# A change to a kernel

A Trainium2 kernel in raw Bass. Each change is traced through the code before it is run; then its result is given, and at the end why.

## The inputs

The reference program's inputs, by name, type and shape:

~~~text
x: float32 [32, 32, 256]
ctx_1024: float32 [32, 257, 256]
mask_BxSxS_ik0: int32 [32, 32, 32]
mask_BxS2_if0: int32 [32, 257]
L0_xattn_Wq1: float32 [256, 512]
L0_xattn_Wk1: float32 [256, 512]
L0_xattn_Wv1: float32 [256, 512]
L0_xattn_Wk2: float32 [256, 512]
L0_xattn_Wv2: float32 [256, 512]
L0_xattn_Wo: float32 [512, 256]
L0_xattn_bo: float32 [256]
L0_attn_Wq: float32 [256, 256]
L0_attn_bq: float32 [256]
L0_attn_Wk: float32 [256, 256]
L0_attn_bk: float32 [256]
L0_attn_Wv: float32 [256, 256]
L0_attn_bv: float32 [256]
L0_attn_Wg: float32 [256, 256]
L0_attn_bg: float32 [256]
L0_attn_gamma: float32 [16]
L0_ffn_gate_w: float32 [8, 256]
L0_ffn_gate_b: float32 [8]
L0_ffn_w1: float32 [8, 256, 1024]
L0_ffn_b1: float32 [8, 1024]
L0_ffn_w2: float32 [8, 1024, 256]
L0_ffn_b2: float32 [8, 256]
L0_ffn_sw1: float32 [256, 1024]
L0_ffn_sb1: float32 [1024]
L0_ffn_sw2: float32 [1024, 256]
L0_ffn_sb2: float32 [256]
L1_xattn_sa_w: float32 [6, 4, 256, 256]
L1_xattn_sa_b: float32 [6, 4, 256]
L1_xattn_ca_w: float32 [6, 4, 256, 256]
L1_xattn_ca_b: float32 [6, 4, 256]
L1_xattn_ln_g: float32 [6, 3, 256]
L1_xattn_ln_b: float32 [6, 3, 256]
L1_xattn_w1: float32 [6, 256, 1024]
L1_xattn_b1: float32 [6, 1024]
L1_xattn_w2: float32 [6, 1024, 256]
L1_xattn_b2: float32 [6, 256]
L1_attn_Wqkv: float32 [256, 768]
L1_attn_Wo: float32 [256, 256]
L1_attn_bo: float32 [256]
L1_ffn_g1: float32 [256]
L1_ffn_be1: float32 [256]
L1_ffn_mix_w: float32 [256, 256]
L1_ffn_mix_b: float32 [256]
L1_ffn_g2: float32 [256]
L1_ffn_be2: float32 [256]
L1_ffn_router_w: float32 [256, 8]
L1_ffn_w1: float32 [8, 256, 1024]
L1_ffn_b1: float32 [8, 1024]
L1_ffn_w2: float32 [8, 1024, 256]
L1_ffn_b2: float32 [8, 256]
L2_xattn_Wk: float32 [256, 256]
L2_xattn_bk: float32 [256]
L2_xattn_Wv: float32 [256, 256]
L2_xattn_bv: float32 [256]
L2_xattn_Wq: float32 [256, 256]
L2_xattn_bq: float32 [256]
L2_xattn_Woff: float32 [80, 256]
L2_xattn_boff: float32 [80]
L2_xattn_Wo: float32 [256, 256]
L2_xattn_bo: float32 [256]
L2_attn_proj_mat: float32 [16, 128]
L2_attn_Wq: float32 [256, 256]
L2_attn_bq: float32 [256]
L2_attn_Wk: float32 [256, 256]
L2_attn_bk: float32 [256]
L2_attn_Wv: float32 [256, 256]
L2_attn_bv: float32 [256]
L2_attn_Wo: float32 [256, 256]
L2_attn_bo: float32 [256]
L2_ffn_w_gate: int32 [768, 256]
L2_ffn_w_up: int32 [768, 256]
L2_ffn_w_down: int32 [256, 768]
L3_xattn_Wq: float32 [256, 256]
L3_xattn_bq: float32 [256]
L3_xattn_Wkv: float32 [512, 256]
L3_xattn_bkv: float32 [512]
L3_xattn_q_gamma: float32 [16]
L3_xattn_q_beta: float32 [16]
L3_xattn_k_gamma: float32 [16]
L3_xattn_k_beta: float32 [16]
L3_xattn_Wproj: float32 [256, 256]
L3_xattn_bproj: float32 [256]
L3_attn_a_logit: float32 [256]
L3_attn_W_dx: float32 [272, 256]
L3_attn_b_dx: float32 [256]
L3_attn_W_x: float32 [272, 256]
L3_attn_b_x: float32 [256]
L3_attn_W_gx: float32 [256, 256]
L3_attn_b_gx: float32 [256]
L3_attn_W_ga: float32 [256, 256]
L3_attn_b_ga: float32 [256]
L3_attn_W_o: float32 [256, 256]
L3_attn_b_o: float32 [256]
L3_ffn_Wq: float32 [256, 256]
L3_ffn_bq: float32 [256]
L3_ffn_Wk: float32 [256, 256]
L3_ffn_bk: float32 [256]
L3_ffn_Wv: float32 [256, 256]
L3_ffn_bv: float32 [256]
L3_ffn_Wp: float32 [256, 256]
L3_ffn_bp: float32 [256]
L3_ffn_Wr: float32 [15, 256]
L3_ffn_br: float32 [15]
L3_ffn_Ws: float32 [2, 256]
L3_ffn_bs: float32 [2]
L3_ffn_temperature: float32 [16, 1, 1]
L3_ffn_query_embedding: float32 [16, 1, 16]
~~~

## The kernel

This version passes the check below. Parts that the changes do not touch are left out, as marked.

~~~python
from contextlib import ExitStack
import numpy as np
import concourse.bass as bass
from concourse import mybir
F32 = mybir.dt.float32
I32 = mybir.dt.int32
ALU = mybir.AluOpType
ACT = mybir.ActivationFunctionType
AX = mybir.AxisListType
P = 128
NB = 32
LQ = 32
LK = 257
D = 256
DC = D // P
GB = P // LQ
NG = NB // GB
# ... lines 18 to 120 left out
    def link(ins, behind=0):
        count[0] += 1
        ins.then_inc(sem, 1)
        if count[0] > behind:
            eng.wait_ge(sem, count[0] - behind)
# ... lines 126 to 133 left out
def power(E, pool, s, n, out, x, add, exponent="minus_half"):
    pool.wait_ge(s["var_ready"], n + 1)
    E.nc.gpsimd.tensor_scalar(out, x, add, None, ALU.add).then_inc(s["added_eps"], 1)
    pool.wait_ge(s["added_eps"], n + 1)
    e = E.c(exponent)[:, 0:out.free_size()]
    if len(out.shape) == 3:
        e = e.unsqueeze(2)
    E.nc.gpsimd.tensor_tensor(out, out, e, ALU.pow).then_inc(s["power_ready"], 1)
# ... lines 142 to 145 left out
    E.nc.all_engine_barrier(sem_only=True)
def send_for(E, name, pairs):
    if name not in E.loads:
        E.loads[name] = (E.st.enter_context(E.nc.semaphore(f"{name}_weights")), len(pairs))
# ... lines 150 to 164 left out
def joint_attention(E, tag, wq, wkT, wv, wo, own_w, rows, ctx_rows, value_weights, send_later):
# ... lines 166 to 176 left out
    for it in range(T + 3):
# ... lines 178 to 188 left out
    with ExitStack() as st:
        s, handles = signals(st, nc, tag, "n_ready job_done evac_dve evac_act scores_done max_ready exp_done transposed copied_dve copied_act "
                             "pv_done heads_ready turned attn_copied x_done ctx0 ctx1 rows0 rows1 rows2 zeroed dve_step var_ready added_eps power_ready")
        def sb(name, shape):
            return st.enter_context(nc.sbuf_tensor(f"{tag}_{name}", shape, F32))
        n_sb, stats, nT, ytmp = sb("n", [P, D]), sb("stats", [P, 9]), sb("nT", [P, DC, P]), sb("ytmp", [P, D])
# ... lines 195 to 201 left out
        def wait_evacuated(eng, n):
            eng.wait_ge(s["evac_" + jobs[n][2]], evacuated[n])
        def live(K):
            return REST + dh * (K % 2), dh * (1 - K % 2)
        with nc.Block(no_gpsimd_drain=True) as block:
# ... lines 207 to 223 left out
            def _(pe):
# ... lines 225 to 230 left out
                def job(kind, arg):
# ... lines 232 to 277 left out
                def scores(K):
                    g, j = K // GB, K % GB
                    for t in range(2):
                        wait_evacuated(pe, number["QK", (g, 1, t)])
                    wait_evacuated(pe, number["k1", g])
                    await_context(g)
                    if K:
                        pe.wait_ge(s["exp_done"], 2 * K)
                    for i in range(M):
                        for t in range(2):
                            half = slice(dh * t, dh * (t + 1))
                            mm(ps[LQ * i:LQ * (i + 1), SCORE + t, 0:LQ], qT[half, g % 2, i, LQ * j:LQ * (j + 1)], KT[half, g % 2, j, i], start=True, stop=True)
                    for t in range(2):
                        for c in range(DC):
                            last = mm(ps[:, SCORE + t, LQ:KS], QK[:, g % 2, c, t, j], E.ctx[:, g % 2, c, j * LK:(j + 1) * LK], start=c == 0, stop=c == DC - 1)
                    last.then_inc(s["scores_done"], 1)
# ... lines 294 to 346 left out
            def _(dve):
# ... lines 348 to 353 left out
                def take(kind, arg):
                    n = number[kind, arg]
                    dve.wait_ge(s["job_done"], n + 1)
                    o = bank(n)
                    if kind == "q":
                        last = v.tensor_scalar(qT[:, arg % 2].rearrange("p m t -> p (m t)"), o, 0.125, None, ALU.mult)
                    elif kind == "QK":
                        g, c, t = arg
                        last = v.tensor_copy(QK[:, g % 2, c, t].rearrange("p j (i q) -> p j i q", i=M), o.rearrange("p (i j q) -> p j i q", i=M, j=GB))
                    elif kind == "PC":
                        last = v.tensor_copy(PC[:, arg % 2].rearrange("p c t x -> p (c t x)"), o)
                    elif kind == "rest":
                        if arg < 3:
                            dve.wait_ge(s["zeroed"], 3)
                        else:
                            dve.wait_ge(s["pv_done"], 2 * (arg - 3) + 2)
                        v.tensor_copy(rest[0:REST, arg % 3], o[0:REST])
                        last = v.tensor_copy(rest[dh:dh + REST, arg % 3], o[dh:dh + REST])
                    elif kind == "y":
                        dve.wait_ge(value_weights[0], 16 * value_weights[1])
                        v.tensor_tensor(ytmp[:], o[:, 0:D], rows["bo"], ALU.add).then_inc(s["evac_dve"], 1)
                        dve.wait_ge(s["evac_dve"], evacuated[n])
                        v.tensor_tensor(E.x[:, arg], ytmp[:], E.x[:, arg], ALU.add).then_inc(s["x_done"], 1)
                        dve.wait_ge(s["x_done"], arg + 1)
                        return
                    last.then_inc(s["evac_dve"], 1)
# ... lines 380 to 426 left out
            def _(act):
                a = nc.scalar.activation
                def take(kind, arg):
                    n = number[kind, arg]
                    act.wait_ge(s["job_done"], n + 1)
                    o = bank(n)
                    if kind == "n":
                        if arg:
                            act.wait_ge(s["job_done"], number["rest", 2 * arg - 1] + 1)
                        last = nc.scalar.copy(nT[:].rearrange("p c t -> p (c t)"), o[:, 0:D])
                    elif kind == "k1":
                        if arg >= 2:
                            act.wait_ge(s["scores_done"], GB * (arg - 1))
                        last = nc.scalar.copy(KT[:, arg % 2], o.rearrange("p (m j q) -> p j m q", m=M, j=GB))
                    elif kind == "QK":
                        g, c, t = arg
                        last = nc.scalar.copy(QK[:, g % 2, c, t].rearrange("p j (i q) -> p j i q", i=M), o.rearrange("p (i j q) -> p j i q", i=M, j=GB))
                    last.then_inc(s["evac_act"], 1)
# ... lines 445 to 454 left out
                def copy_transposed(K):
                    act.wait_ge(s["transposed"], K + 1)
                    if K >= 2:
                        act.wait_ge(s["pv_done"], K - 1)
                    nc.scalar.copy(pT[:, K % 2, 0].rearrange("p c t -> p (c t)"), ps[:, TURN, 0:3 * P]).then_inc(s["copied_act"], 1)
                def copy_turned(K):
                    g, j = K // GB, K % GB
                    act.wait_ge(s["turned"], K + 1)
# ... lines 463 to 477 left out
def context_attention(E, tag, wq, wk, wv, wo, rows, bq, bk, norm, last_v):
    nc, ps = E.nc, E.ps
    U = DC * GB
    KC = 2
    KW = KC * P
# ... lines 483 to 490 left out
    for it in its:
# ... lines 492 to 497 left out
        for job in placed:
# ... lines 499 to 502 left out
    for job in jobs:
        seen[job[3]] += 1
        evacuated.append(("evac_" + job[3], seen[job[3]]))
    with ExitStack() as st:
# ... lines 507 to 509 left out
        def sb(name, shape):
            return st.enter_context(nc.sbuf_tensor(f"{tag}_{name}", shape, F32))
        n_sb, stats, nT, qT = sb("n", [P, D]), sb("stats", [P, 9]), sb("nT", [P, DC, P]), sb("qT", [P, DC, P])
        qblk = sb("qblk", [P, 2, DC, GB, 2 * LQ])
        KT, V = sb("KT", [P, 2, DC, GB * KW]), sb("V", [P, 2, GB, KC, D])
# ... lines 515 to 520 left out
        sq, rstd = sb("sq", [P, 2, DC, 2 * KW]), sb("rstd", [P, DC, 2 * KW])
        last_k, last_r, less_last = sb("last_k", [P, DC, NB]), sb("last_r", [P, DC, NB]), sb("less_last", [P, DC, NB])
        def need_evacuated(eng, tile, kind, arg=None):
            name, n = evacuated[at[tile, kind, arg]]
            eng.wait_ge(s[name], n)
        def need_job(eng, tile, kind, arg=None):
            eng.wait_ge(s["job_done"], at[tile, kind, arg] + 1)
        def need(eng, name, n):
            if n > 0:
                eng.wait_ge(s[name], n)
        with nc.Block(no_gpsimd_drain=True) as blk:
# ... lines 532 to 535 left out
                        need_job(sp, tile - 2, "V", GB - 1)
# ... lines 537 to 540 left out
            def _(pe):
                mm, tr = nc.tensor.matmul, nc.tensor.transpose
                def job(n, tile, kind, arg, e):
# ... lines 544 to 588 left out
                def scores(K):
                    tile, cc, j = K // U, K % U // GB, K % GB
                    if K % U == 0:
                        need_evacuated(pe, tile, "qvar")
                        pe.wait_ge(s["keys_ready"], (tile + 1) * 2)
                    need(pe, "exp_done", 2 * K)
                    for a in range(2):
                        for r in (0, 2, 1, 3):
                            rows, half = slice(32 * r, 32 * (r + 1)), slice(64 * (r % 2), 64 * (r % 2 + 1))
                            last = mm(ps[half, r // 2, a * KW:(a + 1) * KW], qblk[rows, tile % 2, cc, j + a], KT[rows, tile % 2, cc, (j + a) * KW:(j + a + 1) * KW], start=True, stop=True)
                    last.then_inc(s["scores_done"], 1)
# ... lines 600 to 607 left out
                def values(K):
# ... lines 609 to 615 left out
                        need_evacuated(pe, tile, "V", GB - 1)
# ... lines 617 to 619 left out
                    last.then_inc(s["pv_done"], 1)
# ... lines 621 to 641 left out
            def _(dve):
# ... lines 643 to 652 left out
                def take(n, tile, kind, arg, e):
# ... lines 654 to 675 left out
                            need(dve, "pv_done", (tile - 1) * U)
# ... lines 677 to 716 left out
                def own_heads(half):
                    tile, cc = half // DC, half % DC
                    dve.wait_ge(s["pv_done"], (half + 1) * GB)
# ... lines 720 to 724 left out
                    own, last_share = blend[:, 0], blend[:, 1]
# ... lines 726 to 730 left out
                    v.tensor_tensor(at, own, last_share, ALU.add).then_inc(s["heads_ready"], 1)
# ... lines 732 to 752 left out
            def _(act):
                a = nc.scalar.activation
                def take(n, tile, kind, arg, e):
# ... lines 756 to 763 left out
                    if kind == "kvar":
# ... lines 765 to 767 left out
                        a(rstd[:, m], o, ACT.Ln, scale=1.0 / 16, bias=E.c("eps5")).then_inc(s["evac_act"], 1)
                        if m == DC - 1:
                            need_evacuated(act, tile, "kvar", arg)
                            a(rstd[:], rstd[:], ACT.Exp, scale=-0.5).then_inc(s["rstd_ready"], 1)
# ... lines 772 to 809 left out
                for it in its:
                    early = 0
                    if 0 <= it - 2 < UNITS:
                        K = it - 2
                        act.wait_ge(s["transposed"], K + 1)
                        need(act, "pv_done", K - 3)
                        nc.scalar.copy(pT[:, K % 4].rearrange("p t c x -> p (t c x)"), ps[:, TURN]).then_inc(s["copied"], 1)
                    if 0 <= it < UNITS and it % 2 == 0:
                        for b in by_unit[it][0:1]:
                            take(*b)
                        early = 1
                        exponentials(it)
                    for b in by_unit[it][early:]:
                        take(*b)
# ... lines 824 to 826 left out
def self_attention(E, tag, w, bq=None, bk=None, rope=None, unit_norm=False, query_scale=None, decay=None, bv_row=None, gate_row=None,
                   bv_cols=None, bo=None, heads_gate=None):
    nc, ps = E.nc, E.ps
    SC, VAL, RING, RB = 0, 2, 6, 2
    wq, wk, wv, wo = w
    gated = gate_row is not None
    norms = unit_norm or query_scale is not None
# ... lines 834 to 840 stand in the diff
    number = {j: i for i, j in enumerate(jobs)}
    evacuated = []
    seen = {"dve": 0, "act": 0}
    for kind, _ in jobs:
        seen[engine_of[kind]] += 1
# ... lines 846 to 856 stand in the diff
        attn, attnT = sb("attn", [2, D]), sb("attnT", [2, DC, P])
        gate = sb("gate", [3, D]) if gated else None
        if heads_gate is not None:
            y_all, share, best = sb("y_all", [NG, D + 17]), sb("share", [6, GB]), sb("best", [GB, 8])
# ... lines 861 to 863 left out
        def wait_evacuated(eng, kind, tile):
            name, n = evacuated[number[kind, tile]]
            eng.wait_ge(s[name], n)
# ... lines 867 to 873 stand in the diff
            @block.tensor
            def _(pe):
                mm, tr = nc.tensor.matmul, nc.tensor.transpose
                def job(kind, g):
# ... lines 878 to 885 left out
                    elif kind == "qk":
# ... lines 887 to 894 left out
                    elif kind == "gate":
                        for c in range(DC):
                            last = mm(o[:, 0:D], nT[:, g % 2, c], wo[:, c], start=c == 0, stop=c == DC - 1)
                    elif kind == "rot":
                        wait_evacuated(pe, "qk", g)
                        last = mm(o, E.c(rope), qk[:, g % 2].rearrange("p a b -> p (a b)"), start=True, stop=True)
# ... lines 901 to 904 left out
                def scores(g):
                    pe.wait_ge(s["qblk_ready"], g + 1)
                    if g:
                        pe.wait_ge(s["shifted" if decay is None else "pT_ready"], g)
                    for c in range(DC):
                        for j in range(GB):
                            for r in (0, 2, 1, 3):
                                rows = slice(32 * r, 32 * (r + 1))
                                last = mm(ps[64 * (r % 2):64 * (r % 2 + 1), SC + r // 2, (GB * c + j) * LQ:(GB * c + j + 1) * LQ], qblk[rows, g % 2, c, j],
                                          qk[rows, g % 2, 2 + c, LQ * j:LQ * (j + 1)], start=True, stop=True)
                    last.then_inc(s["scores_done"], 1)
                def values(g):
                    pe.wait_ge(s["pT_ready"], g + 1)
                    wait_spread(pe, g)
                    if g:
                        pe.wait_ge(s["attn_ready" if gated else "y_taken"], g)
                    for c in range(DC):
                        for t in range(2):
                            for turn in range(4):
                                for b in range(4):
                                    j, h = (b + turn) % 4, 8 * c + 4 * t + b
                                    rows, at = slice(LQ * b, LQ * (b + 1)), (8 * t + GB * c + j) * LQ
                                    last = mm(ps[LQ * j:LQ * (j + 1), VAL + b, (2 * c + t) * 16:(2 * c + t + 1) * 16], pT[rows, g % 2, at:at + LQ],
                                              V[rows, g % 3, j, 16 * h:16 * (h + 1)], start=True, stop=True)
                    last.then_inc(s["pv_done"], 1)
                def turned(g):
                    pe.wait_ge(s["attn_ready"], g + 1)
                    for c in range(DC):
                        last = tr(ps[:, VAL, P + c * P:P + (c + 1) * P], attn[:, g % 2, c * P:(c + 1) * P], E.c("ident"))
                    last.then_inc(s["turned"], 1)
                def output(g):
                    pe.wait_ge(s["attnT_ready"], g + 1)
                    for c in range(DC):
                        last = mm(ps[:, VAL + 1, P:P + D], attnT[:, g % 2, c], wo[:, c], start=c == 0, stop=c == DC - 1)
                    if heads_gate is not None:
                        for c in range(DC):
                            last = mm(ps[:, VAL + 1, P + D:P + D + 17], attnT[:, g % 2, c], E.small("Wrs")[:, c], start=c == 0, stop=c == DC - 1)
                    last.then_inc(s["y_ready"], 1)
                job("n", 0)
# ... lines 944 to 965 stand in the diff
            def _(dve):
                v = nc.vector
                link = chain(dve, s["dve_step"])
                def statistics(g):
                    link(v.bn_stats(stats[:, g, 0:6], E.x[:, g]))
                    v.bn_aggr(stats[:, g, 6:8], stats[:, g, 0:6]).then_inc(s["var_ready"], 1)
                def normalise(g):
                    dve.wait_ge(s["power_ready"], g + 1)
# ... lines 974 to 976 left out
                def shift(g):
                    dve.wait_ge(s["scores_done"], g + 1)
                    both = ps[:, SC:SC + 2, 0:8 * LQ].rearrange("p t (a k) -> p t a k", k=LQ)
                    if decay is not None:
                        for t in range(2):
                            last = v.tensor_tensor(probs[:, g % 2, t].rearrange("p (c j) k -> p c j k", c=DC), both[:, t].rearrange("p (c j) k -> p c j k", c=DC),
                                                   decay[:, t].unsqueeze(2).to_broadcast([P, DC, GB, LQ]), ALU.mult)
                        link(last)
                        if g >= 2:
                            dve.wait_ge(s["pv_done"], g - 1)
                        v.transpose(pT[:, g % 2], probs[:, g % 2].rearrange("p t a k -> p (t a k)")).then_inc(s["pT_ready"], 1)
                        return
                    link(v.tensor_reduce(top[:], both, AX.X, ALU.max))
                    v.tensor_tensor(probs[:, g % 2], both, top[:].unsqueeze(3).to_broadcast([P, 2, 8, LQ]), ALU.subtract).then_inc(s["shifted"], 1)
                def divide(g):
# ... lines 992 to 995 left out
                    if g >= 2:
                        dve.wait_ge(s["pv_done"], g - 1)
                    v.transpose(pT[:, g % 2], probs[:, g % 2].rearrange("p t a k -> p (t a k)")).then_inc(s["pT_ready"], 1)
# ... lines 999 to 1013 stand in the diff
                        wait_evacuated(dve, "qk", g)
                    v.tensor_tensor(tmp[:, 0:norm_cols], q2, q2, ALU.mult).then_inc(s["squared"], 1)
# ... lines 1016 to 1021 stand in the diff
                            link(v.tensor_scalar(qk[:, g % 2, m], qk[:, g % 2, m], query_scale[0][:, m:m + 1], query_scale[1][:, m:m + 1], ALU.add, ALU.mult))
                def two_heads(g):
                    for m in range(DC):
                        last = v.tensor_tensor(qblk[:, g % 2, m].rearrange("p j (h q) -> p j h q", h=2), qk[:, g % 2, m].rearrange("p (j q) -> p j q", j=GB).unsqueeze(2).to_broadcast([P, GB, 2, LQ]),
                                               E.c("qmask32").unsqueeze(1).unsqueeze(3).to_broadcast([P, GB, 2, LQ]), ALU.mult)
                    last.then_inc(s["qblk_ready"], 1)
                def gate_input(g):
                    wait_job(dve, "gate", g)
                    v.tensor_tensor(gate[:, g % 3], bank(number["gate", g])[:, 0:D], gate_row, ALU.add).then_inc(s["evac_dve"], 1)
                def gated_sum(g):
                    dve.wait_ge(s["pv_done"], g + 1)
                    dve.wait_ge(s["gate_ready"], g + 1)
                    heads = "p (a b d) -> p b a d"
                    v.tensor_tensor(attn[:, g % 2].rearrange(heads, a=4, b=4), ps[:, VAL:VAL + 4, 0:64].rearrange("p b (a d) -> p b a d", d=16),
                                    gate[:, g % 3].rearrange(heads, a=4, b=4), ALU.mult).then_inc(s["attn_ready"], 1)
                    dve.wait_ge(s["attn_ready"], g + 1)
                    link(v.tensor_tensor(E.x[:, g], E.x[:, g], attn[:, g % 2], ALU.add))
                def take_output(g):
                    dve.wait_ge(s["y_ready"], g + 1)
                    y = attn[:, g % 2]
                    v.tensor_tensor(y, ps[:, VAL + 1, P:P + D], bo, ALU.add).then_inc(s["y_taken"], 1)
                    dve.wait_ge(s["y_taken"], g + 1)
                    link(v.tensor_tensor(E.x[:, g], E.x[:, g], y, ALU.add))
                def gate_heads(i):
                    logits = y_all[:, GB * i:GB * (i + 1), D:D + 17]
                    dve.wait_ge(s["y_taken"], GB * (i + 1))
                    link(v.tensor_tensor(logits, logits, heads_gate.unsqueeze(1).to_broadcast([P, GB, 17]), ALU.add))
# ... lines 1049 to 1051 left out
                    for lo, hi, k in parts:
                        last = v.tensor_tensor(logits[:, :, lo:hi], logits[:, :, lo:hi], share[:, k].unsqueeze(2).to_broadcast([P, GB, hi - lo]), ALU.subtract)
                        last.then_inc(s["scored"], 1)
                    dve.wait_ge(s["gate_exp"], i + 1)
# ... lines 1056 to 1070 left out
                        link(v.tensor_tensor(E.x[:, GB * i + g], E.x[:, GB * i + g], y, ALU.add))
                statistics(0)
                statistics(1)
                normalise(0)
# ... lines 1075 to 1082 stand in the diff
                        gate_heads((it - 3) // GB)
                    if tile_in(it) and bv_row is not None:
                        take_values(it)
                    if tile_in(it) and rope:
# ... lines 1087 to 1092 stand in the diff
                        divide(it - 1)
                    if tile_in(it - 2) and gated:
                        gated_sum(it - 2)
                    if tile_in(it + 2):
                        normalise(it + 2)
                    if tile_in(it + 3):
                        statistics(it + 3)
# ... lines 1100 to 1119 stand in the diff
                def take(kind, g):
                    if engine_of[kind] != "act":
                        return
                    o = bank(number[kind, g])
                    wait_job(act, kind, g)
                    if kind == "n":
                        last = nc.scalar.copy(nT[:, g % 2].rearrange("p c t -> p (c t)"), o[:, 0:D])
                    elif kind == "qk":
                        if g >= 2:
                            act.wait_ge(s["scores_done"], g - 1)
                        if bq is None:
                            last = nc.scalar.copy(qk[:, g % 2].rearrange("p a b -> p (a b)"), o)
                        else:
                            for i in range(4):
                                b = (bq, bk)[i // 2]
# ... lines 1135 to 1141 stand in the diff
                            act.wait_ge(s["qblk_ready"], g)
                        a(rstd[:, 0:norm_cols], o[:, 0:norm_cols], ACT.Ln, bias=E.c("eps6" if unit_norm else "zero")).then_inc(s["evac_act"], 1)
                        wait_evacuated(act, "norm", g)
                        a(rstd[:, 0:norm_cols], rstd[:, 0:norm_cols], ACT.Exp, scale=-0.5).then_inc(s["rstd_ready"], 1)
                        return
                    last.then_inc(s["evac_act"], 1)
# ... lines 1148 to 1151 left out
                def heads(g):
                    act.wait_ge(s["pv_done"], g + 1)
                    if g >= 2 and heads_gate is None:
                        act.wait_ge(s["y_taken"], g - 1)
                    nc.scalar.copy(attn[:, g % 2].rearrange("p (a b d) -> p b a d", a=4, b=4), ps[:, VAL:VAL + 4, 0:64].rearrange("p b (a d) -> p b a d", d=16)).then_inc(s["attn_ready"], 1)
                def turned(g):
                    act.wait_ge(s["turned"], g + 1)
                    if g >= 2:
                        act.wait_ge(s["y_ready"], g - 1)
                    for c in range(DC):
                        o = ps[:, VAL, P + c * P:P + (c + 1) * P]
                        last = nc.scalar.copy(attnT[:, g % 2, c], o) if bv_cols is None else a(attnT[:, g % 2, c], o, ACT.Identity, bias=bv_cols[:, c:c + 1])
                    last.then_inc(s["attnT_ready"], 1)
                def keep_output(g):
                    act.wait_ge(s["y_ready"], g + 1)
                    nc.scalar.copy(y_all[:, g], ps[:, VAL + 1, P:P + D + 17]).then_inc(s["y_taken"], 1)
                def exponentiate_odds(i):
                    act.wait_ge(s["scored"], 2 * (i + 1))
                    a(odds[:], y_all[:, GB * i:GB * (i + 1), D:D + 17], ACT.Exp).then_inc(s["gate_exp"], 1)
                if norms:
                    nc.scalar.preload_act_table_set("natural_log_exp_and_others")
                take("n", 0)
                for it in range(NG + 3):
                    if tile_in(it):
# ... lines 1176 to 1198 stand in the diff
    HALVES = [range(0, NG // 2), range(NG // 2, NG)]
    with ExitStack() as st:
        s, handles = signals(st, nc, tag, "n_ready nT_psum nT_ready dve_step var_ready added_eps power_ready")
        n_sb = st.enter_context(nc.sbuf_tensor(f"{tag}_n8", [P, NG, D], F32))
        stats = st.enter_context(nc.sbuf_tensor(f"{tag}_stats", [P, NG, 9], F32))
        with nc.Block(no_gpsimd_drain=True) as block:
# ... lines 1205 to 1212 left out
            def _(pool):
                for i, tiles in enumerate(HALVES):
                    power(E, pool, s, i, stats[:, tiles[0]:tiles[-1] + 1, 8:9], stats[:, tiles[0]:tiles[-1] + 1, 7:8], 1e-5)
# ... lines 1216 to 1221 left out
            def _(dve):
                v = nc.vector
                link = chain(dve, s["dve_step"])
                for tiles in HALVES:
# ... lines 1226 to 1230 left out
                    last.then_inc(s["var_ready"], 1)
                for i, tiles in enumerate(HALVES):
                    dve.wait_ge(s["power_ready"], i + 1)
# ... lines 1234 to 1236 left out
def mlp_block(E, s, bufs, nT, steps, chunks, func, glu=False, loads=(), norm=None):
# ... lines 1238 to 1242 left out
    with nc.Block(no_gpsimd_drain=True) as block:
# ... lines 1244 to 1304 left out
        def _(dve):
            v = nc.vector
            link = chain(dve, s["dve_step"])
            def add(i):
# ... lines 1309 to 1317 left out
                if norm:
# ... lines 1319 to 1329 left out
                    last.then_inc(s["var_ready"], 1)
                    dve.wait_ge(s["power_ready"], i + 1)
# ... lines 1332 to 1351 left out
def expert_layer(E, tag, w12, b1, func, gating, pre=None, shared=None, behind=None, norm_to=None):
# ... lines 1353 to 1357 left out
    TURNS, MIXED, LOGITS, RANKS, COMB, Y = ([0, 1] if pre else [0, 1, 2, 3]), [2, 3, 6, 7], 4, 5, 4, 6
# ... lines 1359 to 1366 left out
    with ExitStack() as st:
# ... lines 1368 to 1370 left out
        def sb(name, shape, dt=F32, rows=P):
            return st.enter_context(nc.sbuf_tensor(f"{tag}_{name}", [rows] + shape, dt))
        n_sb, nT, stats = sb("n8", [NG, D]), sb("nT", [DC, NG * P]), sb("stats", [NG, 9])
# ... lines 1374 to 1386 left out
        with nc.Block(no_gpsimd_drain=True) as block:
            @block.sync
            def _(sp):
# ... lines 1390 to 1402 left out
                for b in range(NBLK + 2):
# ... lines 1404 to 1414 left out
                    if b >= 2:
                        sp.wait_ge(s["y_ready"], b - 1)
# ... lines 1417 to 1422 left out
            def _(pe):
                mm, tr = nc.tensor.matmul, nc.tensor.transpose
                def turn_rows(kind, g):
# ... lines 1426 to 1431 left out
                    last.then_inc(s["turned"], 1)
# ... lines 1433 to 1495 left out
                def down(n):
# ... lines 1497 to 1503 left out
                    if n >= 2:
                        pe.wait_ge(*((s["y_ready"], n - 2 - T + 1) if n - 2 >= T else (s["added"], n - 1)))
# ... lines 1506 to 1546 left out
            def _(pool):
                made = 0
                def norm(tiles):
# ... lines 1550 to 1731 left out
                        v.tensor_copy(y[:, b % 2], ps[:, Y + (n - 1) % 2, 0:D]).then_inc(s["y_ready"], 1)
# ... lines 1733 to 1783 left out
def decoder_layers(E, A):
    nc, ps = E.nc, E.ps
    KC = 2
    VC = GB * KC
    KW = KC * P
# ... lines 1789 to 1814 left out
    with ExitStack() as st:
# ... lines 1816 to 1818 left out
        def sb(name, shape):
            return st.enter_context(nc.sbuf_tensor(f"layers_{name}", [P] + shape, F32))
        nT, qT, qblk = sb("nT", [DC, P]), sb("qT", [DC, P]), sb("qblk", [2, DC, GB, 2 * LQ])
        KT, V = sb("KT", [2, DC, GB * KW]), sb("V", [2, VC, D])
# ... lines 1823 to 1832 left out
        stats = {k: sb(f"stats_{k}", [9]) for k in ("ca", "sa", "dm")}
# ... lines 1834 to 1849 left out
        for job in jobs:
# ... lines 1851 to 1853 left out
        for n, job in enumerate(jobs):
# ... lines 1855 to 1860 left out
        def need_evacuated(eng, pos, kind, arg=None):
            name, n = evacuated[at[pos, kind, arg]]
            eng.wait_ge(s[name], n)
        def need_job(eng, pos, kind, arg=None):
# ... lines 1865 to 1875 left out
        with nc.Block(no_gpsimd_drain=True) as blk:
# ... lines 1877 to 1912 left out
            def _(pe):
                mm, tr = nc.tensor.matmul, nc.tensor.transpose
                def job(n, step, u, kind, arg, engine):
# ... lines 1916 to 1996 left out
                def scores(k, pos, cc, j):
                    tile = pos % NG
                    if k % U == 0:
                        pe.wait_ge(s["qblk_ready"], pos + 1)
                        need_evacuated(pe, pos, "K", (DC - 1, 1))
                    need(pe, "exp_done", 2 * k)
                    for a in range(2):
                        for r in (0, 2, 1, 3):
                            rows, half = slice(32 * r, 32 * (r + 1)), slice(64 * (r % 2), 64 * (r % 2 + 1))
                            last = mm(ps[half, r // 2, a * KW:(a + 1) * KW], qblk[rows, tile % 2, cc, j + a], KT[rows, tile % 2, cc, (j + a) * KW:(j + a + 1) * KW], start=True, stop=True)
                    last.then_inc(s["scores_done"], 1)
# ... lines 2008 to 2041 left out
            def _(dve):
                v = nc.vector
                link = chain(dve, s["dve_step"])
                norms = [0]
# ... lines 2046 to 2061 left out
                def take(n, step, u, kind, arg, engine):
# ... lines 2063 to 2085 left out
                    else:
                        norm = {"Y": "ca", "S7": "sa", "D3": "dm"}[kind]
# ... lines 2088 to 2103 left out
                def own_heads(k, pos, cc, j):
# ... lines 2105 to 2110 left out
                    own, last_share = blend[:, 0], blend[:, 1]
# ... lines 2112 to 2172 left out
            def _(act):
                a = nc.scalar.activation
                def take(n, step, u, kind, arg, engine):
# ... lines 2176 to 2296 left out
NS = NK * LQ
def sampled_attention(E, A, pack, bo):
# ... lines 2299 to 2313 left out
    for it in range(last_step + 1):
# ... lines 2315 to 2332 left out
    with ExitStack() as st:
# ... lines 2334 to 2336 left out
        def sb(name, shape, dt=F32):
            return st.enter_context(nc.sbuf_tensor(f"l2x_{name}", shape, dt))
        mask_ints, mask = sb("mask_ints", [NB, LK], I32), sb("mask", [NB, LK])
        count, diag, length, inverse = sb("count", [NB, 1]), sb("diag", [NB, NB]), sb("length", [P, NB]), sb("inverse", [P, NB])
        n_sb, stats, nT, ytmp = sb("n", [P, D]), sb("stats", [P, 9]), sb("nT", [P, DC, P]), sb("ytmp", [P, D])
        loc, turns, ix = sb("loc", [80, P]), sb("turns", [80, P]), sb("ix", [80, 2, 2, P])
        edge, own = sb("edge", [P, 2, NS]), sb("own", [P, 4, NB])
# ... lines 2344 to 2357 left out
        def wait_evacuated(eng, n):
            eng.wait_ge(s["evac_" + jobs[n][2]], evacuated[n])
        with nc.Block(no_gpsimd_drain=True) as blk:
# ... lines 2361 to 2411 left out
            def _(pe):
# ... lines 2413 to 2437 left out
                def job(kind, arg):
# ... lines 2439 to 2489 left out
            def _(dve):
# ... lines 2491 to 2502 left out
                def take(kind, g):
                    dve.wait_ge(s["job_done"], number[kind, g] + 1)
                    return bank(number[kind, g])
# ... lines 2506 to 2553 left out
                    v.tensor_tensor(e3, e3, top[:].unsqueeze(1).to_broadcast([P, NK, LQ]), ALU.add).then_inc(s["scored"], 1)
# ... lines 2555 to 2569 left out
                    v.tensor_reduce(attnT[:, g % 2, :, LQ * j:LQ * (j + 1)], av.rearrange("p (g k q) -> p g q k", g=4, k=NK), AX.X, ALU.add).then_inc(s["attn_ready"], 1)
# ... lines 2571 to 2645 left out
            def _(act):
# ... lines 2647 to 2655 left out
                def take(kind, arg):
                    n = number[kind, arg]
                    act.wait_ge(s["job_done"], n + 1)
                    if kind == "n":
                        dst, src = nT[:].rearrange("p c t -> p (c t)"), bank(n)[:, 0:D]
                    else:
                        K, c = arg
                        if K >= NKV:
                            act.wait_ge(s["skv_done"], K - NKV + 1)
                        dst, src = KV[:, K % NKV, c], bank(n)
                    nc.scalar.copy(dst, src).then_inc(s["evac_act"], 1)
# ... lines 2667 to 2740 left out
def fourier_attention(E, w, rows, bq, bk, proj):
# ... lines 2742 to 2748 left out
    with ExitStack() as st:
        s, handles = signals(st, nc, "four", "n_ready nT_psum nT_ready qk_psum qk_ready v_psum v_ready p_done turns_ready rounded frac_ready sin_ready abs_ready cos_ready "
                             "scores_done masked o_done o_ready oT_psum oT_ready y_ready x_done dve_step var_ready added_eps power_ready")
        def sb(name, shape):
            return st.enter_context(nc.sbuf_tensor(f"four_{name}", [P] + shape, F32))
        n_sb, stats, nT = sb("n", [2, D]), sb("stats", [NG, 9]), sb("nT", [DC, P])
        qk, v_sb = sb("qk", [2, 4, P]), sb("v", [2, D])
        turns, frac, rnd = sb("turns", [2, 1024]), sb("frac", [2, 1024]), sb("rnd", [1024])
        sin, cos, sc, o_sb, oT, ytmp = sb("sin", [2, 1024]), sb("cos", [2, 1024]), sb("sc", [2, 4, P]), sb("o", [D]), sb("oT", [DC, P]), sb("ytmp", [D])
        half_pi = sb("half_pi", [1])
        fill(E, "four", [(half_pi[:], float(np.pi / 2))])
        with nc.Block(no_gpsimd_drain=True) as block:
            @block.tensor
            def _(pe):
# ... lines 2763 to 2794 left out
                def scores(hc):
                    pe.wait_ge(s["sin_ready"], hc + 1)
                    pe.wait_ge(s["cos_ready"], hc + 1)
                    if hc >= 2:
                        pe.wait_ge(s["masked"], hc - 1)
                    for a in range(4):
                        for i, f in enumerate((cos, sin)):
                            last = mm(ps[:, 4 + hc % 2, a * P:(a + 1) * P], f[:, hc % 2, 512 + a * P:512 + (a + 1) * P], f[:, hc % 2, a * P:(a + 1) * P], start=i == 0, stop=i == 1)
                    last.then_inc(s["scores_done"], 1)
# ... lines 2804 to 2822 left out
                def output(g):
# ... lines 2824 to 2826 left out
                    last.then_inc(s["y_ready"], 1)
# ... lines 2828 to 2853 left out
            def _(dve):
                v = nc.vector
                link = chain(dve, s["dve_step"])
                def statistics(g):
                    link(v.bn_stats(stats[:, g, 0:6], E.x[:, g]))
                    v.bn_aggr(stats[:, g, 6:8], stats[:, g, 0:6]).then_inc(s["var_ready"], 1)
                def normalise(g):
                    dve.wait_ge(s["power_ready"], g + 1)
# ... lines 2862 to 2882 left out
                def output(g):
                    dve.wait_ge(s["y_ready"], g + 1)
# ... lines 2885 to 2912 left out
            def _(act):
# ... lines 2914 to 2938 left out
                for k in range(ALL):
# ... lines 2940 to 2945 left out
                    a(cos[:, k % 2], turns[:, k % 2], ACT.Sin, scale=-TURN, bias=half_pi[:]).then_inc(s["cos_ready"], 1)
# ... lines 2947 to 2959 left out
def gated_mlp(E, w_ints, up, down):
    nc = E.nc
    HC = HID // P
    with ExitStack() as st:
        s, handles = signals(st, nc, "glu", MLP_SIGNALS)
        t, pre = signals(st, nc, "deq", "scaled")
        nT = st.enter_context(nc.sbuf_tensor("glu_nT", [P, DC, NG * P], F32))
# ... lines 2967 to 2977 left out
        mlp_block(E, s, (hid, sil), nT, steps, HC, None, glu=True)
        end_round(nc, handles)
def gated_recurrence(E, w, rows):
# ... lines 2981 to 2984 left out
    with ExitStack() as st:
        def sb(name, shape):
            return st.enter_context(nc.sbuf_tensor(f"rec_{name}", [P] + shape, F32))
# ... lines 2988 to 2993 left out
        with nc.Block(no_gpsimd_drain=True) as block:
            @block.tensor
            def _(pe):
# ... lines 2997 to 3013 left out
                for half in range(2):
                    pe.wait_ge(s["scan_done"], half + 1)
                    for t in range(HALF // P):
# ... lines 3017 to 3026 left out
                        last.then_inc(s["y_ready"], 1)
# ... lines 3028 to 3045 left out
            def _(dve):
# ... lines 3047 to 3050 left out
                v.tensor_scalar(keep[:], keep[:], -1.0, 1.0, ALU.mult, ALU.add).then_inc(s["var_ready"], 1)
                dve.wait_ge(s["power_ready"], 1)
# ... lines 3053 to 3072 left out
                for n in range(NG):
                    dve.wait_ge(s["y_ready"], n + 1)
# ... lines 3075 to 3101 left out
def build(nc, A, only=None):
    with ExitStack() as st:
        def sb(name, shape, dt=F32):
            return st.enter_context(nc.sbuf_tensor(name, shape, dt))
        E = Core()
        E.nc, E.st, E.loads = nc, st, {}
        E.ps = st.enter_context(nc.psum_tensor("banks", [P, 8, 512], F32))
        E.x, E.h = sb("x_state", [P, NG, D]), sb("h_state", [P, NG, D])
        E.z = E.h
        E.ctx = sb("ctx_tiles", [P, 2, DC, CT])
        E.ctx_dram = A["ctx"]
        E.wA, E.wB, E.wC = sb("weights_a", [P, WA]), sb("weights_b", [P, WB]), sb("weights_c", [P, WC])
        E.rA, E.rB, E.rC = (sb(f"rows_{k}", [P, ROW, D]) for k in "abc")
# ... lines 3115 to 3118 left out
        E.last = sb("last_keys", [P, DC, NB])
        proj = sb("proj", [P, 8, P])
        E.cols = cols
        E.c = lambda n: const[:, CONST_AT[n][0]:sum(CONST_AT[n])]
        E.col = lambda n: cols[:, COL_AT[n][0]:sum(COL_AT[n])]
        E.small = lambda n: small[:, SMALL_AT[n][0]:sum(SMALL_AT[n])].rearrange("p (c n) -> p c n", c=DC)
        E.short = lambda n: short[:, SHORT_AT[n][0]:sum(SHORT_AT[n])]
        def cut(w, at, names, out=D):
# ... lines 3127 to 3142 left out
        ints.append((E.wB[:, 0:2 * HID].bitcast(I32).rearrange("p (c n) -> p c n", c=HID // P), chunked(A["w_down"])))
        def at(pairs):
            return [p[0] for p in pairs]
        E.sorted_rows = nc.dram_tensor("sorted_rows", (NBLK, P, D), F32).ap()
# ... lines 3147 to 3152 stand in the diff
        send_for(E, "L0x", [(E.ctx[:, 0], A["ctx"][0]), wv2, wv1, (L0x_wo, chunked(A["L0_xattn_Wo"]))] + rows(E.rA, 0, ["L0_xattn_bo"]))
        fill(E, "proj", [(proj[:], 0.0), (E.h[:], 0.0)])
        await_weights(E, "first")
        run = lambda n: only is None or n in only
# ... lines 3157 to 3166 left out
        E.layer = layer_buffers(E, sb)
# ... lines 3168 to 3170 left out
        if run(1):
            fill(E, "floor", [(E.layer.floor[:], -10000.0)])
            prepare_decay(E, gamma_sb, decay)
            self_attention(E, "l0a", at(L0a), bq=E.col("L0_attn_bq"), bk=E.col("L0_attn_bk"), rope="rot_pairs", decay=decay.rearrange("p (t c) k -> p t c k", t=2),
# ... lines 3175 to 3205 left out
        if run(8):
            gate, up, down = [i[0].bitcast(F32) for i in ints]
            gated_mlp(E, list(zip((gate, up, down), at(ints))), [gate, up], down)
        await_weights(E, "L3x")
        if run(9):
            with ExitStack() as own:
                cw = [own.enter_context(nc.sbuf_tensor(f"centred{i}", [P, DC, D], F32)) for i in range(2)]
                cb = own.enter_context(nc.sbuf_tensor("centred_bias", [P, 4], F32))
                last_v = own.enter_context(nc.sbuf_tensor("last_values", [P, DC, NB], F32))
                wq, wk, wv, wp = at(L3x)
                prepare_centred(E, (wq, wk), cw, (E.col("L3_xattn_bq"), E.col("L3_xattn_bkv")[:, 0:2]), cb, wv, E.col("L3_xattn_bkv")[:, 2:4], last_v)
                context_attention(E, "l3x", cw[0][:], cw[1][:], wv, wp, {"bv": E.rB[:, 0], "bo": E.rB[:, 1]}, bq=cb[:, 0:2], bk=cb[:, 2:4],
                                norm=[E.col(n) for n in ("q_gamma", "q_beta", "k_gamma", "k_beta")], last_v=last_v)
# ... lines 3219 to 3299 left out
~~~

## The check

Each version is built for the chip and then run in the instruction-level simulator with its race detector on. The run must end, and the outputs must be finite and agree with the reference within bounds. A version can fail by a data race, a semaphore race, a deadlock, NaN or inf, wrong values, a read of memory that it has not written, or a refusal by the build. The simulator fills memory that was never written with NaN and refuses most reads of bytes that still belong to an earlier tile. The race detector takes semaphore waits and drains, with what follows from them, as order. Queue order serves between TensorE's matmuls and transposes, except in the row-tile case below; on another engine it does not order a compute instruction's write after an earlier compute instruction's read, whatever the distance. It also counts as data races, when nothing orders them, two engines on one PSUM bank and 32-partition quadrant, reads included; two matmuls from different row tiles of one tiling mode into one bank and quadrant; and two Pool instructions in which different Q7 cores both read or both write the same 16 partitions, the cores being counted from each operand's start partition. A wait on an engine's compute instruction covers its earlier compute instructions. Most reads of SBUF or PSUM bytes last written under another tensor's name are refused, padding included.

## Change 1, to the kernel above

~~~diff
--- before.py
+++ after.py
@@ -834,7 +834,7 @@
     norm_cols = 4 * P if unit_norm else 2 * P
     engine_of = {"n": "act", "qk": "act", "v": "dve" if bv_row is not None else "act",
                  "rot": "dve", "gate": "dve", "norm": "act"}
-    kinds = ["qk", "v"] + (["rot"] if rope else []) + (["gate"] if gated else []) + ["n"] + (["norm"] if norms else [])
+    kinds = ["qk", "n", "v"] + (["rot"] if rope else []) + (["gate"] if gated else []) + (["norm"] if norms else [])
     jobs = [("n", 0)]
     for step in range(NG):
         jobs += [(k, step + (k == "n")) for k in kinds if k != "n" or step + 1 < NG]
@@ -846,11 +846,12 @@
         evacuated.append(("evac_" + engine_of[kind], seen[engine_of[kind]]))
     with ExitStack() as st:
         s, handles = signals(st, nc, tag, "n_ready job_done evac_dve evac_act rotated squared logs rstd_ready qblk_ready scores_done shifted exp_done pT_ready "
-                             "pv_done attn_ready turned attnT_ready y_ready y_taken gate_in gate_ready scored gate_exp v_spread0 v_spread1 dve_step var_ready added_eps power_ready")
+                             "pv_done attn_ready cosine_ready turned attnT_ready y_ready y_taken gate_in gate_ready scored gate_exp v_stored v_spread0 v_spread1 dve_step var_ready added_eps power_ready")
         def sb(name, shape):
             return st.enter_context(nc.sbuf_tensor(f"{tag}_{name}", [P] + shape, F32))
         n_sb, stats, nT, qk = sb("n", [2, D]), sb("stats", [NG, 9]), sb("nT", [2, DC, P]), sb("qk", [2, 4, P])
         tmp, rstd = sb("tmp", [4 * P]), sb("rstd", [4 * P])
+        turned_qk = sb("turned_qk", [4 * P]) if rope else None
         V_own = sb("V_own", [2, D])
         V, qblk = sb("V", [3, GB, D]), sb("qblk", [2, DC, GB, 2 * LQ])
         probs, pT, top, total = sb("probs", [2, 2, 8, LQ]), sb("pT", [2, 16 * LQ]), sb("max", [2, 8]), sb("sum", [2, 8])
@@ -867,7 +868,7 @@
         def wait_job(eng, kind, tile):
             eng.wait_ge(s["job_done"], number[kind, tile] + 1)
         def wait_spread(eng, tile):
-            eng.wait_ge(s[f"v_spread{tile % 2}"], 16 * GB * 4 * (tile // 2 + 1))
+            eng.wait_ge(s[f"v_spread{tile % 2}"], 16 * 4 * (tile // 2 + 1))
         def tile_in(g):
             return 0 <= g < NG
         with nc.Block(no_gpsimd_drain=True) as block:
@@ -944,22 +945,22 @@
                 for it in range(NG + 2):
                     if tile_in(it):
                         job("qk", it)
-                    if tile_in(it - 1):
-                        scores(it - 1)
+                    if tile_in(it + 1):
+                        job("n", it + 1)
                     if tile_in(it):
                         job("v", it)
                         if rope:
                             job("rot", it)
+                    if tile_in(it - 1):
+                        scores(it - 1)
                     if tile_in(it - 2):
                         values(it - 2)
                     if tile_in(it) and gated:
                         job("gate", it)
+                    if tile_in(it) and norms:
+                        job("norm", it)
                     if tile_in(it - 2) and not gated:
                         turned(it - 2)
-                    if tile_in(it + 1):
-                        job("n", it + 1)
-                    if tile_in(it) and norms:
-                        job("norm", it)
                     if tile_in(it - 2) and not gated:
                         output(it - 2)
             @block.vector
@@ -999,15 +1000,17 @@
                 def take_values(g):
                     wait_job(dve, "v", g)
                     if g >= 2:
-                        wait_spread(dve, g - 2)
+                        dve.wait_ge(s["v_stored"], 16 * (g - 1))
                     v.tensor_tensor(V_own[:, g % 2], bank(number["v", g])[:, 0:D], bv_row, ALU.add).then_inc(s["evac_dve"], 1)
                 def rotate(g):
                     wait_job(dve, "rot", g)
-                    q4, t4 = qk[:, g % 2].rearrange("p a (j q) -> p (a j) q", j=GB), tmp.rearrange("p (a q) -> p a q", q=LQ)
+                    q4 = qk[:, g % 2].rearrange("p a b -> p (a b)")
+                    t4 = tmp.rearrange("p (a q) -> p a q", q=LQ)
                     v.tensor_tensor(t4, bank(number["rot", g]).rearrange("p (a q) -> p a q", q=LQ), E.c("sin").unsqueeze(1).to_broadcast([P, 16, LQ]), ALU.mult).then_inc(s["evac_dve"], 1)
-                    link(v.tensor_tensor(q4, q4, E.c("cos").unsqueeze(1).to_broadcast([P, 16, LQ]), ALU.mult))
                     wait_evacuated(dve, "rot", g)
-                    link(v.tensor_tensor(q4, q4, t4, ALU.add))
+                    dve.wait_ge(s["cosine_ready"], g + 1)
+                    v.tensor_tensor(q4, turned_qk[:], tmp[:], ALU.add).then_inc(s["rotated"], 1)
+                    dve.wait_ge(s["rotated"], g + 1)
                 def square(g):
                     q2 = qk[:, g % 2].rearrange("p a b -> p (a b)")[:, 0:norm_cols]
                     if not rope:
@@ -1016,6 +1019,15 @@
                 def scale(g):
                     q2 = qk[:, g % 2].rearrange("p a b -> p (a b)")[:, 0:norm_cols]
                     dve.wait_ge(s["rstd_ready"], g + 1)
+                    if unit_norm:
+                        own = qk[:, g % 2, 2:4].rearrange("p a b -> p (a b)")
+                        v.tensor_tensor(own, own, rstd[:, 2 * P:4 * P], ALU.mult)
+                        for h in range(2):
+                            last = v.scalar_tensor_tensor(qblk[:, g % 2].rearrange("p m j (h q) -> p m j h q", h=2)[:, :, :, h],
+                                                          qk[:, g % 2, 0:2].rearrange("p m (j q) -> p m j q", j=GB), E.c("qmask32")[:, h:h + 1],
+                                                          rstd[:, 0:2 * P].rearrange("p (m j q) -> p m j q", m=DC, j=GB), ALU.mult, ALU.mult)
+                        last.then_inc(s["qblk_ready"], 1)
+                        return
                     link(v.tensor_tensor(q2, q2, rstd[:, 0:norm_cols], ALU.mult))
                     if query_scale is not None:
                         for m in range(DC):
@@ -1075,8 +1087,6 @@
                 normalise(1)
                 statistics(2)
                 for it in range(NG + 3):
-                    if tile_in(it - 1):
-                        shift(it - 1)
                     if tile_in(it - 3) and not gated and heads_gate is None:
                         take_output(it - 3)
                     if heads_gate is not None and it - 3 in (GB - 1, NG - 1):
@@ -1087,6 +1097,8 @@
                         rotate(it)
                     if tile_in(it) and norms:
                         square(it)
+                    if tile_in(it - 1):
+                        shift(it - 1)
                     if tile_in(it) and gated:
                         gate_input(it)
                     if tile_in(it - 1) and decay is None:
@@ -1100,20 +1112,29 @@
                     if tile_in(it):
                         if norms:
                             scale(it)
-                        two_heads(it)
+                        if not unit_norm:
+                            two_heads(it)
             @block.sync
             def _(sp):
                 for g in range(NG):
                     wait_evacuated(sp, "v", g)
+                    sp.dma_start(E.value_rows[g], V_own[:, g % 2]).then_inc(s["v_stored"], 16)
+                    sp.wait_ge(s["v_stored"], 16 * (g + 1))
                     if g >= 3:
                         sp.wait_ge(s["pv_done"], g - 2)
-                    for j in range(GB):
-                        for b in range(4):
-                            sp.dma_start(V[LQ * b:LQ * (b + 1), g % 3, j], V_own[LQ * j:LQ * (j + 1), g % 2]).then_inc(s[f"v_spread{g % 2}"], 16)
+                    for b in range(4):
+                        sp.dma_start(V[LQ * b:LQ * (b + 1), g % 3], E.value_rows[g].rearrange("(j p) d -> p j d", j=GB)).then_inc(s[f"v_spread{g % 2}"], 16)
             @block.gpsimd
             def _(pool):
-                for g in range(NG):
-                    power(E, pool, s, g, stats[:, g, 8:9], stats[:, g, 7:8], 1e-5)
+                for g in range(NG + 3):
+                    if rope and g >= 3:
+                        wait_evacuated(pool, "qk", g - 3)
+                        if g >= 4:
+                            pool.wait_ge(s["rotated"], g - 3)
+                        nc.gpsimd.tensor_tensor(turned_qk.rearrange("p (a q) -> p a q", q=LQ), qk[:, (g - 3) % 2].rearrange("p a (j q) -> p (a j) q", j=GB),
+                                                E.c("cos").unsqueeze(1).to_broadcast([P, 16, LQ]), ALU.mult).then_inc(s["cosine_ready"], 1)
+                    if g < NG:
+                        power(E, pool, s, g, stats[:, g, 8:9], stats[:, g, 7:8], 1e-5)
             @block.scalar
             def _(act):
                 a = nc.scalar.activation
@@ -1135,7 +1156,7 @@
                                 last = a(qk[:, g % 2, i], o[:, i * P:(i + 1) * P], ACT.Identity, bias=b[:, i % 2:i % 2 + 1])
                     elif kind == "v":
                         if g >= 2:
-                            wait_spread(act, g - 2)
+                            act.wait_ge(s["v_stored"], 16 * (g - 1))
                         last = nc.scalar.copy(V_own[:, g % 2], o[:, 0:D])
                     elif kind == "norm":
                         if g:
@@ -1176,23 +1197,23 @@
                         take("qk", it)
                     if tile_in(it - 3) and heads_gate is not None:
                         keep_output(it - 3)
+                    if heads_gate is not None and it - 3 in (GB - 1, NG - 1):
+                        exponentiate_odds((it - 3) // GB)
+                    if tile_in(it + 1):
+                        take("n", it + 1)
+                    if tile_in(it):
+                        take("v", it)
                     if tile_in(it - 1) and decay is None:
                         exponentials(it - 1)
-                    if heads_gate is not None and it - 3 in (GB - 1, NG - 1):
-                        exponentiate_odds((it - 3) // GB)
-                    if tile_in(it):
-                        take("v", it)
                     if tile_in(it - 2) and not gated:
                         heads(it - 2)
                     if tile_in(it) and gated:
                         wait_evacuated(act, "gate", it)
                         a(gate[:, it % 3], gate[:, it % 3], ACT.Silu).then_inc(s["gate_ready"], 1)
+                    if tile_in(it) and norms:
+                        take("norm", it)
                     if tile_in(it - 2) and not gated:
                         turned(it - 2)
-                    if tile_in(it + 1):
-                        take("n", it + 1)
-                    if tile_in(it) and norms:
-                        take("norm", it)
         end_round(nc, handles)
 def feature_major(E, tag, nT):
     nc, ps = E.nc, E.ps
@@ -3147,6 +3168,7 @@
         E.scattered = st.enter_context(nc.semaphore("rows_scattered"))
         E.gathered = [st.enter_context(nc.semaphore(f"rows_gathered_{g}")) for g in range(NG)]
         E.sorted_out = nc.dram_tensor("sorted_out", (NBLK, P, D), F32).ap()
+        E.value_rows = nc.dram_tensor("value_rows", (NG, P, D), F32).ap()
         E.positions = nc.dram_tensor("positions", (2, NG, GB, 16 * NK * LQ), F32).ap()
         wk2T, wv2, wq1, wk1, wv1 = L0x
         send_for(E, "first", [(E.x[:], A["x"].rearrange("(g p) d -> p g d", p=P)), (const[:], A["const"]), wq1, wk2T, wk1])
~~~

### Trace

**Step 1, the hunks in order.**
- `kinds`: the "n" job moves from near the end to second place. It sets job numbers, ring banks 6 and 7 and the evacuation counts.
- Signals and buffers: new `cosine_ready` and `v_stored`; new `turned_qk` [P, 512] F32 with `rope`.
- `wait_spread`: 256 per tile pair becomes 64.
- PE loop: n, v and rot go before `scores`; norm goes before `turned`.
- `take_values` and ACT's "v": the wait changes from `wait_spread(g - 2)` to `v_stored`.
- `rotate`: the cosine product goes to Pool; new `rotated` increments.
- `scale`: a `unit_norm` branch writes `qblk` directly.
- DVE loop: `shift` moves later; `two_heads` is skipped under `unit_norm`.
- sync: a store to DRAM `value_rows[g]`, then four loads into `V`.
- Pool: NG + 3 trips with cosine products.
- ACT loop: n and v move earlier, norm before `turned`.
- `build`: DRAM `value_rows` (8, 128, 256).

**Step 2, job numbers.** With rope, jobs run n0; qk0, n1, v0, rot0; and so on. At it=0 PE issues qk0, n1, v0, rot0. At it=4 it issues qk4, n5, v4, rot4. At it=7 "n" is dropped by both `step + 1 < NG` and `tile_in(it + 1)`. With gate and norm the tail is gate, norm in both places. ACT takes qk, n, v, norm and DVE takes v, rot, gate, so each engine's evacuation counts follow job order. The PE ring wait is in left-out lines.

**Step 3, can nT be overwritten early?** n(it+1) writes `nT[:, (it+1)%2]`, last read by qk, v and gate of tile it-1. ACT's `wait_job(act, kind, g)` for n(it+1) follows all of those on PE. That closes it.

**Step 4, is there a cycle?** Middle trip, it=4. `scores(3)` needs `qblk_ready` 4, from DVE trip 3, and `shifted` or `pT_ready` 3, from `shift(2)` in DVE trip 3. `values(2)` needs `pT_ready` 3 (trip 3) and `y_taken` 2, from `take_output(1)` at the head of DVE trip 4, whose `y_ready` 2 comes from PE trip 3. norm(4) needs `squared` 5, issued before `shift(3)`. ACT's norm(4) follows `exponentials(3)`, which needs `shift(3)`, whose scores PE already issued. `turned(2)` on PE needs only `heads(2)`, which precedes ACT's norm. At trips 8 to 10 only drains of older tiles remain. No cycle appears in the printed lines.

**Step 5, rotation.** Pool trip g=3 makes cosine(0) after `wait_evacuated(pool, "qk", 0)`; trip 7 makes cosine(4) after `rotated` >= 4; trip 10 makes cosine(7). The first write of `turned_qk` precedes its read by `dve.wait_ge(s["cosine_ready"], g + 1)`. Its overwrite waits on `rotated`. DVE's write of `qk` comes after PE's rot read, by `wait_job(dve, "rot", g)`, and after Pool's read, by `cosine_ready`. The next write of `tmp` follows the `rotated` wait. Power(3) sits behind cosine(0) and is needed by `normalise(3)` in DVE trip 1, after `rotate(0)`, so there is no cycle. All Pool operands are SBUF from partition 0, so core shares match.

**Step 6, the unit_norm branch.** The k half is multiplied by `rstd[:, 2 * P:4 * P]`; q goes to `qblk` as q times mask times rstd, the product `two_heads` made. Output [P, 2, 4, 32] matches both inputs. Operands are F32 SBUF with one start quadrant and a [P, 1] scalar. Is the in-place write of k ordered after `square`'s read? `squared`, the norm job and `rstd_ready` form that chain. The k write carries no increment, but the wait on the later `qblk_ready` covers it. ACT's next `rstd` write waits on `qblk_ready`. Whether a call gives both `unit_norm` and `query_scale` is in left-out lines.

**Step 7, moved shift.** In the decay form `probs[:, g % 2]` was read by the transpose of g-2; `link(last)` in `shift(g-1)` waits past it. In the other form `link(v.tensor_reduce(...))` does so. The `pT` rewrite keeps `pv_done` g-1.

**Step 8, layout and bytes of the V route.** `value_rows[g].rearrange("(j p) d -> p j d", j=GB)` gives [32, 4, 256], row 32j + p, as before. Each tile makes four DMAs, 64 counts, which agrees with `16 * 4`. The loads follow the store by `sp.wait_ge(s["v_stored"], 16 * (g + 1))`. `V_own[:, g%2]` is rewritten after `v_stored` 16(g-1), which means store g-2 has landed. `V[:, g%3]` is rewritten after `pv_done` g-2, which covers `values(g-3)`.

**Step 9, who keeps spread g+2 off the semaphore of spread g?** Tiles 0 and 2 both increment `v_spread0`. PE's `values(0)` waits for 64. Formerly v(2) was evacuated only after `wait_spread(..., 0)`, and sync's `wait_evacuated(sp, "v", 2)` inherited that. The removed wait took this order with it.

Present sync stream: store 0, wait `v_stored` 16, four loads +16 each on `v_spread0`; store 1, wait 32, four loads on `v_spread1`; wait evac v2, store 2, wait 48, four loads on `v_spread0`. For g=2 the `if g >= 3` wait is absent. PE issues v(2) in trip 2 before `values(0)`, so evac v2 implies nothing about the wait for 64. Loads of tile 0 and tile 2 can be in flight together, and increments of either can make up 64.

**Step 10, does another wait restore it?** Middle trip, g=4: `pv_done` >= 2 means `values(1)` is done, which waited on spread 1, not spread 2. v(4) precedes `values(2)` on PE. At g=7, `pv_done` >= 5 covers `values(4)`, while the earlier user of `v_spread1` is tile 5. So the gap exists at every tile from 2 on.

Could store g+1, awaited in full on the same queue, prove spread g landed? The Trainium skill's DMA page says completion is not FIFO per issuing engine, and warns that two DMAs in flight sharing a semaphore can satisfy a wait early. It also says a semaphore write follows earlier writes of that SDMA engine, and these shapes (32 and 128 outermost) each give 16 engines, so silicon may hold the order. The check, however, counts semaphore waits and drains, and none names spread g before spread g+2 is issued.

**Step 11, remaining places.** `value_rows` is rewritten by a later call only after PE has waited on every spread and `end_round` has passed. `turned_qk` adds 2 KiB; the full space total cannot be formed from the printed lines.

**Step 12, weighing.** Order, shapes and values close elsewhere. The fault that stands is the `v_spread` semaphore, first reached at `values(0)` with tile 2's loads unordered against its wait. The forecast is a semaphore race; the doubt is whether the detector credits DMA order on one queue.

Verdict before the run: it fails with a semaphore race (chance of passing: 30 in 100).

### Result

The version passed the check. It also gave the right result on a Trainium2 chip.

## Why change 1 passed

A near version deadlocked:

~~~text
DeadlockException: Deadlock detected!
simulate(): machine quiescent with 18 timeline(s) still parked — deadlock:
  core 0 I-4126: parked on SemWait { wait: SyncWait { sync_type: semaphore, id: 146, ant_name: Some("l0a_evac_dve"), wait_mode: sem_ge_imm, wait_value: Some(3), wait_reg: None }, receive_overhead_ns: 12 }
  core 0 I-5099: parked on SemWait { wait: SyncWait { sync_type: semaphore, id: 159, ant_name: Some("l0a_cosine_ready"), wait_mode: sem_ge_imm, wait_value: Some(1), wait_reg: None }, receive_overhead_ns: 7 }
[cut]
~~~

From that version to this one:

~~~diff
--- before.py
+++ after.py
@@ -1128,6 +1128,4 @@
             def _(pool):
                 for g in range(NG + 3):
-                    if g < NG:
-                        power(E, pool, s, g, stats[:, g, 8:9], stats[:, g, 7:8], 1e-5)
                     if rope and g >= 3:
                         wait_evacuated(pool, "qk", g - 3)
@@ -1136,4 +1134,6 @@
                         nc.gpsimd.tensor_tensor(turned_qk.rearrange("p (a q) -> p a q", q=LQ), qk[:, (g - 3) % 2].rearrange("p a (j q) -> p (a j) q", j=GB),
                                                 E.c("cos").unsqueeze(1).to_broadcast([P, 16, LQ]), ALU.mult).then_inc(s["cosine_ready"], 1)
+                    if g < NG:
+                        power(E, pool, s, g, stats[:, g, 8:9], stats[:, g, 7:8], 1e-5)
             @block.scalar
             def _(act):
~~~

Pool's trip order is where this could most easily break. In DVE trip 0, `rotate(0)` waits for `cosine_ready` 1, and only afterwards does `statistics(3)` raise `var_ready` to 4. The near version's Pool trip 3 ran `power` with n = 3 first, so it waited for `var_ready` 4 ahead of the first cosine product. DVE and Pool then waited on each other. The message's `l0a_cosine_ready` wait for 1 is DVE's. The `l0a_evac_dve` wait for 3 is for gate(0), on ACT or PE.

Here the cosine `tensor_tensor` comes before `if g < NG: power(...)`. It needs only the qk(0) evacuation, fed by `normalise(0)` and power trips 0 to 2, whose statistics precede the DVE loop.

The shared `v_spread` semaphores also hold. Sync issues spread 0, then store 1, and waits at `sp.wait_ge(s["v_stored"], 16 * (g + 1))` before spread 2. The skill's DMA page says a semaphore increment lands after every earlier write of its SDMA engine. By its rule for k, outer sizes 32 and 128 give all 16 engines, so the full count covers spread 0. The simulator raised no race; that its detector credits the same order is likely, not shown by a message.

The trace in hindsight. Steps 9 and 10 went wrong. Step 9 said the loads of tile 0 and tile 2 "can be in flight together". Yet the sync stream it wrote out puts waits for `v_stored` 32 and 48 between them, each on a DMA issued after spread 0. Step 10 found the deciding rule, the ordered semaphore write with 16 engines on both transfers. It then set the rule aside on the assumption that only a wait naming `v_spread` counts. The stated check orders by waits "with what follows from them". The shared-semaphore warning concerns two DMAs in flight at once, which these waits exclude. Step 12 built its forecast on this, so the one fault it named is absent.

Step 5 closed the Pool cycle correctly but thinly: it named `normalise(3)` in trip 1 and missed the nearer link, `statistics(3)` in trip 0 after `rotate(0)`.

To carry over. When work is added to an in-order engine's loop, check at the first shared trip that nothing placed ahead of it waits for a signal its consumer sends only later. Before calling a reused DMA semaphore racy, check whether a full-count wait on a later DMA on the same queue and over the same 16 engines already covers the earlier one.
